# A change to a kernel

A Trainium2 kernel in raw Bass. Each change is traced through the code before it is run; then its result is given, and at the end why.

## The inputs

From the reference program:

~~~python
kernel_name = 'mk_conv_seq_d2_conv_nchw512_r2_0c22c0'
~~~

The reference program's inputs, by name, type and shape:

~~~text
x: float32 [4, 256, 32, 32]
L0_conv_Wb: float32 [256, 256]
L0_conv_Wc: float32 [256, 256]
L0_conv_Wd: float32 [256, 256]
L0_conv_gamma: float32 [1]
L1_conv_gamma: float32 [256]
L1_conv_beta: float32 [256]
L1_conv_wq: float32 [256, 256]
L1_conv_bq: float32 [256]
L1_conv_wk: float32 [256, 256]
L1_conv_bk: float32 [256]
L1_conv_wv: float32 [256, 256]
L1_conv_bv: float32 [256]
L1_conv_wp: float32 [256, 256]
L1_conv_bp: float32 [256]
~~~

## The kernel

This version passes the check below. Parts that the changes do not touch are left out, as marked.

~~~python
from contextlib import ExitStack
import concourse.bass as bass
from concourse import mybir
F32 = mybir.dt.float32
F32R = mybir.dt.float32r
F16 = mybir.dt.float16
ALU = mybir.AluOpType
ACT = mybir.ActivationFunctionType
AX_X = mybir.AxisListType.X
P = 128
IMAGES = 4
C = 256
KT = C // P
N = 1024
H = 512
NT = N // P
HEADS = 4
# ... lines 18 to 21 left out
QSCALE = HD ** -0.5
T0_IMAGE = NT
T1_IMAGE = HEADS * NT
T1_BASE = IMAGES * T0_IMAGE
LAG = 2
# ... lines 27 to 35 left out
def ends(parts):
    return [g if isinstance(g, str) else g[0] for g in parts if isinstance(g, str) or g[1] == g[2] - 1]
STEPS1 = {
# ... lines 39 to 45 left out
AV_PARTS = 4
for step in range(T1_IMAGE):
    head_half = (step // AV_PARTS - 1) % 8
    av = ("prev_" if step < AV_PARTS else "") + f"av{head_half}"
    STEPS1.setdefault(step, []).append((av, step % AV_PARTS, AV_PARTS))
PARTS1 = [g for step in range(T1_IMAGE) for g in STEPS1[step]]
LAYER1 = ends(PARTS1)
# ... lines 53 to 55 left out
DVE_TILES = 1
# ... lines 57 to 61 left out
def of_image(parts, first=False, last=False):
    def has(name):
        return not ((first and name.startswith("prev_")) or (last and name.startswith("next_"))
                    or (not first and name.startswith("first_")))
# ... lines 66 to 70 left out
def place_groups():
    last_in = {0: 0, 1: 1, 2: -2, 3: -1}
    places, bases, base = {}, {}, KT
    for stretch, (parts, times) in STRETCHES.items():
# ... lines 75 to 90 left out
class Plan:
# ... lines 92 to 94 left out
        self.base = BASES[stretch] + len(self.names) * repeat
        self.first_image = stretch == "layer0_first"
        self.first, self.last = stretch == "layer1_first", stretch == "layer1_last"
    def has(self, name):
        return name in self.names
    def number(self, name):
        return self.base + self.names.index(name)
    def bank(self, name):
        return self.places[name][0]
    def before(self, name):
# ... lines 105 to 121 left out
TRANS_CREDIT = 4
SPLIT_CREDIT = 2
GROUP_CREDIT = 6
EVAC_CREDIT = 2
FREE_CREDIT = 1
PLANE_CREDIT = 2
PROB_SCALE = 32768.0
TURN_SLOTS = 3
PLANE_SLOTS = 2
TILES_LAYER0 = IMAGES * T0_IMAGE
def turn_count(i, t):
# ... lines 133 to 140 stand in the diff
WEIGHTS = ["b", "c", "d", "q", "k", "v", "p"]
LATER_WEIGHTS = WEIGHTS[2:]
LEAD_IN = [("a0", None), ("a1", None), (None, "d"), ("a2", "q"), ("a3", "k"), (None, "v"), (None, "p")]
# ... lines 144 to 146 left out
def build(nc, x, weights, vecs, out):
    y_dram = nc.dram_tensor("y_scratch", (IMAGES, KT, P, N), F32, kind="Internal").ap()
    ctx = ExitStack()
    with ctx:
        def sb(name, shape, dt=F32, scope=ctx):
            return scope.enter_context(nc.sbuf_tensor(name, shape, dt))
        def sem(name):
            return ctx.enter_context(nc.semaphore(name))
# ... lines 155 to 170 left out
        rsum = sb("rsum", [P, 2])
# ... lines 172 to 182 left out
        pt_hi = sb("pt_hi", [P, 2, NT, H], F32R)
        pt_lo = sb("pt_lo", [P, 2, NT, H], F32R)
        prob = sb("prob", [P, 2, N])
# ... lines 186 to 204 left out
        qk = sb("qk", [P, 2, 2, H], F32R)
# ... lines 206 to 210 left out
        planes = sb("planes", [P, PLANE_SLOTS, 2, N], F16)
        turned = [sb("turned0", [P, 2, NT, P], F16), sb("turned1", [P, 2, NT, P], F16), turned_last]
        rscaled = sb("rscaled", [P, 2])
# ... lines 214 to 231 left out
        y_stored = sem("y_stored")
# ... lines 233 to 235 left out
        rsum_ready = sem("rsum_ready")
        prob_ready = sem("prob_ready")
        rscaled_ready = sem("rscaled_ready")
        low_plane = sem("low_plane")
        turned_hi = [sem(f"turned_hi{n}") for n in range(TURN_SLOTS)]
        turned_lo = [sem(f"turned_lo{n}") for n in range(TURN_SLOTS)]
        last_prob_ready = sem("last_prob_ready")
# ... lines 243 to 248 stand in the diff
        gn_chain = sem("gn_chain")
        gn_var_ready = sem("gn_var_ready")
        gn_root_ready = sem("gn_root_ready")
# ... lines 252 to 258 left out
        h_split = sem("h_split")
# ... lines 260 to 274 left out
        def h_difference(engine, c):
            k, half = c // 2, c % 2
            cols = slice(half * H, (half + 1) * H)
            engine.tensor_tensor(h_lo[:, k, cols], y_in[:, k, half, :], h_hi[:, k, cols].bitcast(F32),
                                 ALU.subtract).then_inc(h_split, 1)
# ... lines 280 to 284 left out
        def group_out(plan, name, cols=slice(0, H)):
# ... lines 286 to 289 left out
        def pt_tile(buf, t):
            return buf[:, (t // 4) % 2, :, (t % 4) * P:(t % 4 + 1) * P]
# ... lines 292 to 297 left out
        def _(sp):
            for s in (y_stored, out_stored, *qk_stacked):
                sp.sem_inc(s, FREE_CREDIT)
            for w in "bc":
                sp.dma_start(w_raw[w][:, :, :], weights[w].rearrange("(k p) c -> p k c", p=P)).then_inc(w_loaded, 16)
            def load_x(i):
                for half in range(X_HALVES):
                    cols = slice(half * H, (half + 1) * H)
                    sp.dma_start(x_raw[:, :, cols], x[i, :, :, cols].rearrange("k p n -> p k n")).then_inc(x_loaded[half], 16)
            load_x(0)
            sp.dma_start(vec[:, :], vecs).then_inc(vec_loaded, 16)
            sp.dma_start(w_later[:, :, :, :].rearrange("p w k c -> p (w k) c"),
                         weights["later"].rearrange("w p c -> p w c")).then_inc(later_loaded, 16)
            def evacuated(plan, name):
                sp.wait_ge(acc_evac, EVAC_CREDIT + plan.number(name) + 1)
            def restack(plan, name):
                r = int(name[-1])
                pair, is_k, half, slot = r // 4, r % 4 >= 2, r % 2, r % 2
                cols = slice(half * H, (half + 1) * H)
                evacuated(plan, name)
                for n in range(2):
                    head, rows = 2 * pair + n, slice(n * HD, (n + 1) * HD)
                    for u in range(2):
                        if is_k:
                            dst, src = k_st[u * HD:(u + 1) * HD, :, head, cols], qk[rows, slot, :, :]
                        else:
                            dst, src = q_st[u * HD:(u + 1) * HD, head, cols], qk[rows, slot, u, :]
                        sp.dma_start(dst.bitcast(F32), src.bitcast(F32)).then_inc(qk_stacked[slot], 16)
            def load_y(i):
                sp.dma_start(y_in[:, :, :, :], y_dram[i].rearrange("k p (a n) -> p k a n", a=2)).then_inc(y_loaded, 16)
            def turn(i, t):
                tile, slot = T0_IMAGE * i + t, t % TURN_SLOTS
                sp.wait_ge(prob_ready, tile + 1)
                freed_by = t - TURN_SLOTS if t >= TURN_SLOTS else (6, 7, 6)[t] - T0_IMAGE
                sp.wait_ge(pt_split, SPLIT_CREDIT + T0_IMAGE * i + freed_by + 1)
                sp.dma_start_transpose(turned[slot][:, 0, :, :], planes[:, t % PLANE_SLOTS, 0, :])\
                    .then_inc(turned_hi[slot], 16)
# ... lines 335 to 340 stand in the diff
            def store_y(i, a):
                sp.wait_ge(y_ready, 4 * i + a + 1)
                sp.dma_start(y_dram[i, a % 2, :, (a // 2) * H:(a // 2 + 1) * H], y_out[:, a, :]).then_inc(y_stored, 16)
            sp.wait_ge(x_split, X_HALVES)
# ... lines 345 to 357 left out
            sp.wait_ge(x_split, X_HALVES * 2)
            load_x(2)
            def first_half(i):
                turn(i, 0)
                turn(i, 1)
                sp.wait_ge(y_stored, FREE_CREDIT + 64 * i - 32)
# ... lines 364 to 368 left out
            for i in range(1, IMAGES - 1):
                first_half(i)
                turn(i, 4)
                sp.wait_ge(y_stored, FREE_CREDIT + 64 * i)
# ... lines 373 to 378 left out
                if i + 2 < IMAGES:
                    sp.wait_ge(x_split, X_HALVES * (i + 2))
# ... lines 381 to 386 left out
            sp.wait_ge(y_stored, FREE_CREDIT + 64 * (IMAGES - 1))
# ... lines 388 to 400 left out
            restack(last_plan, "next_qk5")
            def load_residual(i, half):
                sp.wait_ge(out_stored, FREE_CREDIT + 64 * i + 32 * half)
                for o in range(2):
                    sp.dma_start(y_res[:, o, :], y_dram[i, o, :, half * H:(half + 1) * H]).then_inc(yres_loaded, 16)
            def store(plan, name, i):
                n = int(name[-1])
                evacuated(plan, name)
# ... lines 409 to 435 stand in the diff
                    sp.wait_ge(last_result, KT * side + o + 1)
                    sp.dma_start(out[IMAGES - 1, o, :, H + side * SIDE:H + (side + 1) * SIDE], y_res[:, o, cols])\
                        .then_inc(out_stored, 16)
            sp.wait_ge(out_stored, FREE_CREDIT + IMAGES * 64 + 2 * 16)
        @block.gpsimd
        def _(pool):
            pool.sem_inc(o_split, FREE_CREDIT)
# ... lines 443 to 445 left out
            nc.gpsimd.affine_select(out=ident[:, :], in_=ident[:, :], compare_op=ALU.not_equal, fill=1.0,
                                    base=0, pattern=[[-1, P]], channel_multiplier=1).then_inc(consts_ready, 1)
# ... lines 448 to 454 left out
            def wait_scalar(semaphore, value):
                pool.wait_ge(semaphore, value)
                pool.sem_inc(pool_steps, 1)
            def normalise(t0, t):
                wait_scalar(rsum_ready, t0 + t + 1)
                p = prob[:, t % 2, :]
                nc.gpsimd.tensor_scalar(p, p, rsum[:, t % 2:t % 2 + 1], 1.0, ALU.mult, ALU.mult)\
                    .then_inc(prob_ready, 1)
            def high_plane(i, t):
                if t < PLANE_SLOTS:
                    pool.wait_ge(pt_split, SPLIT_CREDIT + T0_IMAGE * i + t - PLANE_SLOTS + 1)
                else:
                    before = t - PLANE_SLOTS
                    for landed in (turned_hi, turned_lo):
                        pool.wait_ge(landed[before % TURN_SLOTS], turn_count(i, before))
                wait_scalar(rsum_ready, T0_IMAGE * i + t + 1)
# ... lines 471 to 476 stand in the diff
                    wait_scalar(y_loaded, 16 * n + 16)
                    wait_scalar(gn_affine, n + 1)
                y = y_in[:, k, half, :]
                nc.gpsimd.tensor_scalar(y, y, gn_now[:, k:k + 1], gn_now[:, KT + k:KT + k + 1],
                                        ALU.mult, ALU.add).then_inc(h_full, 1)
# ... lines 482 to 484 left out
            def norm_squares(n):
                images = slice(*GN_SETS[n])
                pool.wait_ge(gn_dev_ready, n + 1)
                nc.gpsimd.tensor_tensor(gn_sqdev[:, images, :], gn_dev[:, images, :], gn_dev[:, images, :],
                                        ALU.mult).then_inc(gn_squared, 1)
# ... lines 490 to 501 left out
            with pool.Fori(1, IMAGES - 1) as i:
                for t in range(T0_IMAGE):
# ... lines 504 to 507 left out
            norm_root(0)
            high_plane(IMAGES - 1, 4)
            for c in range(4):
# ... lines 511 to 517 stand in the diff
            def pairs_of(i, names):
                for name in names:
                    if name in PAIR_ENDS:
                        pair_low(i - 1 if name == "prev_av7" else i, int(name[-1]))
# ... lines 522 to 529 stand in the diff
                        norm_root(1)
                    if not plan.last:
                        norm_step(i + 1, s)
                    if s >= PAIR_BEHIND:
                        pairs_of(i, [name for name in head_outputs(STEPS1[s - PAIR_BEHIND]) if plan.has(name)])
            image1(0)
            with pool.Fori(1, IMAGES - 1) as i:
                image1(i)
            image1(IMAGES - 1)
        @block.scalar
        def _(act):
            act.sem_inc(exp_ready, EXP_CREDIT)
# ... lines 542 to 561 stand in the diff
            def weight_high(w):
                nc.scalar.activation(flat(w_hi[w]), flat(w_raw[w]), ACT.Copy,
                                     scale=QSCALE if w == "q" else 1.0).then_inc(w_high, 1)
            def x_part_high(i, half):
                act.wait_ge(x_loaded[half], 16 * i + 16)
                cols = slice(half * H, (half + 1) * H)
                nc.scalar.activation(x_hi[:, :, cols], x_raw[:, :, cols], ACT.Copy).then_inc(x_high, 1)
            def high(dst, plan, name):
                wait_acc(plan.number(name))
                nc.scalar.activation(dst, group_out(plan, name), ACT.Copy).then_inc(acc_high, 1)
# ... lines 572 to 579 left out
            for ct in range(KT):
                wait_acc(ct)
                nc.scalar.activation(wk_hi[:, ct, :], acc[:, ct, 0:C], ACT.Copy).then_inc(acc_high, 1)
# ... lines 583 to 591 left out
            def chunk_high(plan, name, i):
                r = int(name[-1])
                act.wait_ge(qk_stacked[r % 2], FREE_CREDIT + QK_IMAGE * i + CHUNK_DMA * (r // 2))
                wait_acc(plan.number(name))
                nc.scalar.activation(qk[:, r % 2, 0, :], acc[:, plan.bank(name), :], ACT.Identity,
                                     bias=qk_bias(r), scale=1.0).then_inc(acc_high, 1)
# ... lines 598 to 602 left out
            def turned_high(i, t):
                plan = plan0(i)
                if t == 0 and not plan.first_image:
                    wait_acc(plan.base - 5)
                if t == 4 and not plan.first_image:
                    wait_acc(plan.number("prev_av3"))
                act.wait_ge(turned_hi[t % TURN_SLOTS], turn_count(i, t))
                nc.scalar.activation(pt_tile(pt_hi, t), turned[t % TURN_SLOTS][:, 0, :, :], ACT.Copy,
                                     scale=1.0 / PROB_SCALE).then_inc(pt_high, 1)
# ... lines 612 to 618 stand in the diff
                    d_high(0, D_STEPS.index(s))
                if s >= TURN_LAG:
                    turned_high(0, s - TURN_LAG)
            x_part_high(1, 0)
# ... lines 623 to 665 left out
            turned_high(IMAGES - 1, 6)
            chunk_high(last_plan, "next_qk1", 0)
            turned_high(IMAGES - 1, 7)
# ... lines 669 to 675 stand in the diff
                wait_acc(plan.number(name))
                for j in range(2):
                    ins = nc.scalar.activation(
                        v_st[:, 2 * v + j, :, 0, :],
                        acc[:, plan.bank(name), j * C:(j + 1) * C].rearrange("p (h d) -> p h d", d=HD), ACT.Copy)
                ins.then_inc(acc_high, 1)
            def output_rows(plan, name, i):
# ... lines 683 to 685 left out
                wait_acc(plan.number(name))
                if j % 2 == 0:
                    act.wait_ge(o_split, FREE_CREDIT + 4 * i + max(j // 2 - 1, 0))
                nc.scalar.activation(o_sum[rows, pair, :], acc[HD:2 * HD, plan.bank(name), :], ACT.Identity,
                                     bias=vec[rows, BV + pair:BV + pair + 1], scale=1.0).then_inc(o_part, 1)
            def pair_high(plan, name, i):
                pair = (int(name[-1]) // 2) % 2
                act.wait_ge(acc_evac, EVAC_CREDIT + plan.number(name) + 1)
                nc.scalar.activation(o_hi[:, pair, :], o_sum[:, pair, :], ACT.Copy).then_inc(o_high, 1)
# ... lines 695 to 698 left out
            def evacuate(plan, names, i):
                for name in names:
                    if not plan.has(name):
                        continue
                    if name.startswith("next_qk"):
                        chunk_high(plan, name, i + 1)
                    elif name.startswith(("qk", "first_qk")):
                        chunk_high(plan, name, i)
                    elif name.startswith("v"):
                        values_high(plan, name)
                    elif name == "prev_av7":
# ... lines 710 to 737 stand in the diff
                if not plan.last:
                    evacuate(plan, head_outputs(STEPS1[T1_IMAGE - 1]), i)
            image1(0)
            for i in range(1, IMAGES - 1):
                image1(i)
            image1(IMAGES - 1)
            for side, name in enumerate(EPILOGUE_AV):
                cols = slice(side * SIDE, (side + 1) * SIDE)
                wait_acc(plan_epilogue.number(name))
                nc.scalar.activation(o_sum[HD:2 * HD, 1, cols], acc[HD:2 * HD, plan_epilogue.bank(name), 0:SIDE],
                                     ACT.Identity, bias=vec[HD:2 * HD, BV + 1:BV + 2], scale=1.0).then_inc(o_part, 1)
                act.wait_ge(acc_evac, EVAC_CREDIT + plan_epilogue.number(name) + 1)
                nc.scalar.activation(o_hi[:, 1, cols], o_sum[:, 1, cols], ACT.Copy).then_inc(o_high, 1)
        @block.vector
        def _(dve):
            dve.sem_inc(acc_evac, EVAC_CREDIT)
            dve.sem_inc(pt_split, SPLIT_CREDIT)
            def row_max(t0, t):
                dve.wait_ge(scores_ready, t0 + t + 1)
                nc.vector.tensor_reduce(negmax[:, t % 2:t % 2 + 1], scores[:, t % 2, :], AX_X, ALU.max,
                                        negate=True).then_inc(max_ready, 1)
            def recip(t0, t):
                dve.wait_ge(exp_ready, EXP_CREDIT + t0 + t + 1)
                nc.vector.reciprocal(rsum[:, t % 2:t % 2 + 1], rowsum[:, t % 2:t % 2 + 1]).then_inc(rsum_ready, 1)
            def normalise_last(t0, t):
                dve.wait_ge(rsum_ready, t0 + t + 1)
# ... lines 764 to 772 stand in the diff
                                            pt_block(pt_hi, slot, t, h).bitcast(F32),
                                            ALU.subtract).then_inc(pt_split, 1)
            def scaled_reciprocal(i, t):
                dve.wait_ge(rsum_ready, T0_IMAGE * i + t + 1)
                nc.vector.tensor_scalar(rscaled[:, t % 2:t % 2 + 1], rsum[:, t % 2:t % 2 + 1], PROB_SCALE, None,
                                        ALU.mult).then_inc(rscaled_ready, 1)
            def plane_low(i, t):
                dve.wait_ge(rscaled_ready, T0_IMAGE * i + t + 1)
                dve.wait_ge(prob_ready, T0_IMAGE * i + t + 1)
                nc.vector.scalar_tensor_tensor(planes[:, t % PLANE_SLOTS, 1, :], prob[:, t % 2, :],
                                               rscaled[:, t % 2:t % 2 + 1], planes[:, t % PLANE_SLOTS, 0, :],
                                               ALU.mult, ALU.subtract).then_inc(low_plane, 1)
            def wait_acc(number):
                dve.wait_ge(acc_done, GROUP_CREDIT + number + 1)
# ... lines 787 to 792 left out
            def norm_channels(n):
                first, end = GN_SETS[n]
# ... lines 795 to 797 left out
            def norm_deviations(n, plan, name="gn0"):
# ... lines 799 to 801 left out
                wait_acc(plan.number(name))
# ... lines 803 to 818 left out
            def norm_affine(n):
                first, end = GN_SETS[n]
# ... lines 821 to 867 left out
            nc.vector.tensor_scalar(bq8[:, :], vec[:, BQ:BQ + 2], QSCALE, None, ALU.mult).then_inc(w_split, 1)
# ... lines 869 to 874 left out
            def chunk_low(plan, name, highs):
                r = int(name[-1])
                dve.wait_ge(acc_high, highs)
                nc.vector.scalar_tensor_tensor(qk[:, r % 2, 1, :], acc[:, plan.bank(name), :], qk_bias(r),
                                               qk[:, r % 2, 0, :].bitcast(F32),
                                               ALU.add, ALU.subtract).then_inc(acc_evac, 1)
            def result0(i, a, behind=""):
                plan, name = plan0(i + 1 if behind else i), f"{behind}av{a}"
                dve.wait_ge(res_loaded[a // 2], 32 * i + 32)
                wait_acc(plan.number(name))
                nc.vector.scalar_tensor_tensor(y_out[:, a, :], group_out(plan, name), vec[:, GAMMA:GAMMA + 1],
                                               y_out[:, a, :], ALU.mult, ALU.add).then_inc(acc_evac, 1)
            def stats(i, a, behind=""):
                plan, name = plan0(i + 1 if behind else i), f"{behind}av{a}"
                dve.wait_ge(acc_evac, EVAC_CREDIT + plan.number(name) + 1)
                col = ((i * KT + a % 2) * 2 + a // 2) * 6
                nc.vector.bn_stats(y_stats[:, bass.ds(col, 6)], y_out[:, a, :]).then_inc(y_ready, 1)
            def highs0(i, name):
# ... lines 893 to 898 stand in the diff
                recip(T0_IMAGE * i, t)
                scaled_reciprocal(i, t)
            def turned_low(i, t):
                dve.wait_ge(pt_high, T0_IMAGE * i + t + 1)
                dve.wait_ge(turned_lo[t % TURN_SLOTS], turn_count(i, t))
                nc.vector.tensor_scalar(pt_tile(pt_lo, t), turned[t % TURN_SLOTS][:, 1, :, :], 1.0 / PROB_SCALE,
                                        None, ALU.mult).then_inc(pt_split, 1)
# ... lines 906 to 1018 left out
            stats(e, 2)
            chunk_low(last_plan, "next_qk4", highs0(e, "next_qk4"))
            result0(e, 3)
# ... lines 1022 to 1028 stand in the diff
            def values_low(plan, name, highs):
                v = int(name[-1])
                dve.wait_ge(acc_high, highs)
                for j in range(2):
# ... lines 1033 to 1044 left out
            def result(plan, name, i):
                n = int(name[-1])
                o = n % 2
                wait_acc(plan.number(name))
# ... lines 1049 to 1052 left out
            def evacuate(plan, names, i, highs_before):
                for name in names:
# ... lines 1055 to 1067 left out
                    elif name.startswith("av"):
                        output_add(plan, name, i)
                    elif name.startswith("prev_out"):
                        result(plan, name, i - 1)
                    else:
                        result(plan, name, i)
            def image1(i):
# ... lines 1075 to 1082 stand in the diff
                    if s >= SUM_BEHIND and not late:
# ... lines 1084 to 1094 stand in the diff
                        dve.wait_ge(h_split, 4 * i + 4)
                        norm_next(i + 1)
                    if s == 18 and plan.first:
                        norm_affine(1)
                if not plan.last:
                    evacuate(plan, ends(STEPS1[T1_IMAGE - 1]), i, highs)
            image1(0)
# ... lines 1102 to 1104 left out
            for side, name in enumerate(EPILOGUE_AV):
                cols = slice(side * SIDE, (side + 1) * SIDE)
                dve.wait_ge(o_part, 8 * IMAGES + side)
                nc.vector.tensor_tensor(o_sum[HD:2 * HD, 1, cols], acc[0:HD, plan_epilogue.bank(name), 0:SIDE],
                                        o_sum[HD:2 * HD, 1, cols], ALU.add).then_inc(acc_evac, 1)
                dve.wait_ge(o_high, 4 * IMAGES + side)
                nc.vector.tensor_tensor(o_lo[:, 1, cols], o_sum[:, 1, cols], o_hi[:, 1, cols].bitcast(F32),
                                        ALU.subtract).then_inc(side_split, 1)
            dve.wait_ge(yres_loaded, 64 * IMAGES)
            for side, name in enumerate(EPILOGUE_OUT):
                cols = slice(side * SIDE, (side + 1) * SIDE)
                for o in range(KT):
                    dve.wait_ge(last_out, KT * side + o + 1)
# ... lines 1118 to 1121 left out
        def _(pe):
            pe.sem_inc(transposed, TRANS_CREDIT)
# ... lines 1124 to 1129 left out
            def bank_free(plan, name):
                pe.wait_ge(acc_evac, EVAC_CREDIT + plan.before(name) + 1)
            def group(plan, name, pairs, cols=slice(0, H), part=0, parts=1):
                if part == 0:
                    bank_free(plan, name)
                size = len(pairs) // parts
                ins = run(group_out(plan, name, cols), pairs[part * size:(part + 1) * size],
                          part == 0, part == parts - 1)
                if part == parts - 1:
                    ins.then_inc(acc_done, 1)
            def evacuated(number):
                pe.wait_ge(acc_evac, EVAC_CREDIT + number + 1)
# ... lines 1142 to 1154 stand in the diff
                                                  prob[:, t % 2, j * P:(j + 1) * P], ident[:, :])
                    ins.then_inc(transposed, 1)
            w = lambda name: (lambda part, k, cols: (w_hi, w_lo)[part][name][:, k, cols])
            wb, wc, wd, wq, wk, wv, wp = (w(n) for n in "bcdqkvp")
# ... lines 1159 to 1198 left out
            def norm_group(plan, name, n, src, width):
                first, end = GN_SETS[n]
# ... lines 1201 to 1297 left out
            pe.wait_ge(h_split, 4)
# ... lines 1299 to 1309 left out
            values0(e, "av3", 1, 2)
            scores1(0, T1_BASE, 0)
            chunk(last_plan, "next_qk5")
# ... lines 1313 to 1322 stand in the diff
                                   for b in range(NT) for src in (pt_hi, pt_lo)], part=part, parts=parts)
            def project_out(plan, name, i, part, parts):
                n = int(name[-1])
                if n % 2 == 0:
                    pe.wait_ge(o_split, FREE_CREDIT + 4 * i + n + (1 if part + 1 < parts else 2))
                group(plan, name, over_k(lambda part, k: wp(part, k, col(n % 2, P)),
                                         lambda part, k: (o_hi, o_lo)[part][:, k, :]), part=part, parts=parts)
            def run_groups(plan, step, i, t1):
                for g in step:
                    name, part, parts = g if not isinstance(g, str) else (g, 0, 1)
                    if not plan.has(name):
                        continue
                    if name == "next_qk0":
                        pe.wait_ge(h_split, 4 * i + 8)
# ... lines 1337 to 1339 left out
                    elif name == "first_gn1":
                        pe.wait_ge(gn_squared, 2)
                        norm_group(plan, name, 1, gn_sqdev, 1)
# ... lines 1343 to 1351 stand in the diff
                        project_out(plan, name, i - 1, part, parts)
                    else:
# ... lines 1354 to 1360 stand in the diff
            def image1(i):
                plan, t1 = plan1(i), T1_BASE + T1_IMAGE * i
                for s in range(T1_IMAGE):
                    if plan.first and s == 0:
                        run_groups(plan, STEPS1[s], i, t1)
                    if s + LAG < T1_IMAGE:
                        scores1(i, t1, s + LAG)
                    elif not plan.last:
                        scores1(i + 1, t1 + T1_IMAGE, s + LAG - T1_IMAGE)
                    groups_first = plan.last and s >= T1_IMAGE - 2 or plan.first and s == 1
                    if groups_first:
# ... lines 1372 to 1378 stand in the diff
            with pe.Fori(1, IMAGES - 1) as i:
                image1(i)
            image1(IMAGES - 1)
            side_values(0, 1, 2)
            side_values(1)
            pe.wait_ge(o_split, FREE_CREDIT + 4 * IMAGES - 1)
            for side, name in enumerate(EPILOGUE_OUT):
                pe.wait_ge(side_split, side + 1)
                for o in range(KT):
                    run(scores[:, side, o * H:o * H + SIDE],
                        over_k(lambda part, k: wp(part, k, col(o, P)),
                               lambda part, k: (o_hi, o_lo)[part][:, k, col(side, SIDE)])).then_inc(last_out, 1)
# ... lines 1391 to 1414 left out
~~~

## The check

Each version is built for the chip and then run in the instruction-level simulator with its race detector on. The run must end, and the outputs must be finite and agree with the reference within bounds. A version can fail by a data race, a semaphore race, a deadlock, NaN or inf, wrong values, a read of memory that it has not written, or a refusal by the build. The simulator fills memory that was never written with NaN and refuses most reads of bytes that still belong to an earlier tile.

## Change 1, to the kernel above

~~~diff
--- before.py
+++ after.py
@@ -133,8 +133,36 @@
     slot = t % TURN_SLOTS
     per_image = len(range(slot, T0_IMAGE, TURN_SLOTS))
     return 16 * (per_image * i + t // TURN_SLOTS + 1)
-def halves_before(t1):
-    return 2 * t1 - TILES_LAYER0
+TURNED1 = (0, 1,)
+TURNED_IMAGE = len(TURNED1) * T1_IMAGE // 4
+PASSES_IMAGE = (2 * 4 - len(TURNED1)) * T1_IMAGE // 4
+TURNS_OF_SLOT = [IMAGES * len(range(n, T0_IMAGE, TURN_SLOTS)) for n in range(2)]
+def is_turned(i, s):
+    last_half = isinstance(i, int) and i == IMAGES - 1 and s >= T1_IMAGE - 4
+    return s % 4 in TURNED1 and not last_half
+def turned_before(i, s):
+    if s < 0:
+        return TURNED_IMAGE * i
+    return TURNED_IMAGE * i + sum(is_turned(i, n) for n in range(s))
+def transposed_before(i, s):
+    if s < 0:
+        return (T1_IMAGE - TURNED_IMAGE) * i + s
+    return (T1_IMAGE - TURNED_IMAGE) * i + sum(not is_turned(i, n) for n in range(s))
+def high_order(i):
+    order = []
+    for s in range(T1_IMAGE):
+        if s >= 2 and is_turned(i, s - 2):
+            order.append((s - 2, 0))
+        if not is_turned(i, s):
+            order += [(s, 0), (s, 1)]
+    return order
+def turns1(i, s, of_this):
+    within = turned_before(0, s)
+    return 16 * (TURNS_OF_SLOT[within % 2] + TURNED_IMAGE // 2 * i + within // 2 + of_this)
+def high_number(i, s, h=0):
+    return TILES_LAYER0 + PASSES_IMAGE * i + high_order(i).index((s, h)) + 1
+def splits_before(i, s):
+    return TILES_LAYER0 + 2 * transposed_before(i, s)
 BQ, BK, BV, BP, GNW, GNB, GAMMA = 0, 2, 4, 6, 8, 10, 12
 NVEC = 13
 GN_SETS = [(0, IMAGES - 1), (IMAGES - 1, IMAGES)]
@@ -243,6 +271,7 @@
         transposed = sem("transposed")
         pt_high = sem("pt_high")
         pt_split = sem("pt_split")
+        turned_split = sem("turned_split")
         acc_done = sem("acc_done")
         acc_high = sem("acc_high")
         acc_evac = sem("acc_evac")
@@ -335,6 +364,17 @@
                 sp.wait_ge(low_plane, PLANE_CREDIT + tile + 1)
                 sp.dma_start_transpose(turned[slot][:, 1, :, :], planes[:, t % PLANE_SLOTS, 1, :])\
                     .then_inc(turned_lo[slot], 16)
+            def turn1(i, s):
+                d = turned_before(i, s)
+                slot = d % 2
+                sp.wait_ge(prob_ready, T1_BASE + T1_IMAGE * i + s + 1)
+                if d < 2:
+                    sp.wait_ge(pt_split, SPLIT_CREDIT + TILES_LAYER0 - 1 + d)
+                else:
+                    sp.wait_ge(turned_split, d - 1)
+                sp.dma_start_transpose(turned[slot][:, 0, :, :], planes[:, slot, 0, :]).then_inc(turned_hi[slot], 16)
+                sp.wait_ge(low_plane, PLANE_CREDIT + TILES_LAYER0 + d + 1)
+                sp.dma_start_transpose(turned[slot][:, 1, :, :], planes[:, slot, 1, :]).then_inc(turned_lo[slot], 16)
             def load_inputs_of(i, half):
                 for a in (2 * half, 2 * half + 1):
                     sp.dma_start(y_out[:, a, :], x[i, a % 2, :, half * H:(half + 1) * H]).then_inc(res_loaded[half], 16)
@@ -409,27 +449,32 @@
                 sp.dma_start(out[i, n % 2, :, (n // 2) * H:(n // 2 + 1) * H], y_res[:, n % 2, :]).then_inc(out_stored, 16)
             def image1(i):
                 plan = plan1(i)
-                if plan.first:
-                    restack(plan, "first_qk6")
-                    sp.wait_ge(y_stored, FREE_CREDIT + IMAGES * 64)
-                restack(plan, "qk7")
-                if not plan.last:
-                    sp.wait_ge(h_split, 4 * i + 4)
-                    load_y(i + 1)
                 if not plan.first:
-                    store(plan, "prev_out2", i - 1)
-                    store(plan, "prev_out3", i - 1)
-                load_residual(i, 0)
-                for name in plan.names:
-                    if name.startswith("next_qk"):
-                        restack(plan, name)
-                    elif name.startswith("out"):
-                        store(plan, name, i)
-                load_residual(i, 1)
-            image1(0)
-            with sp.Fori(1, IMAGES - 1) as i:
+                    load_residual(i - 1, 1)
+                for s in range(T1_IMAGE):
+                    if is_turned(i, s):
+                        turn1(i, s)
+                    if s == 3 and not plan.last:
+                        sp.wait_ge(h_split, 4 * i + 4)
+                        load_y(i + 1)
+                    if s == 15:
+                        load_residual(i, 0)
+                    for name in ends(STEPS1[s - 1]) if s > 0 else []:
+                        if not plan.has(name):
+                            continue
+                        if "qk" in name:
+                            if name == "qk7" and plan.first:
+                                sp.wait_ge(y_stored, FREE_CREDIT + IMAGES * 64)
+                            restack(plan, name)
+                        elif name.startswith("prev_out"):
+                            store(plan, name, i - 1)
+                        elif name.startswith("out"):
+                            store(plan, name, i)
+                if plan.has("next_qk6"):
+                    restack(plan, "next_qk6")
+            for i in range(IMAGES):
                 image1(i)
-            image1(IMAGES - 1)
+            load_residual(IMAGES - 1, 1)
             for side, name in enumerate(EPILOGUE_OUT):
                 cols = slice(side * SIDE, (side + 1) * SIDE)
                 for o in range(KT):
@@ -471,6 +516,19 @@
                 nc.gpsimd.tensor_scalar(planes[:, t % PLANE_SLOTS, 0, :], prob[:, t % 2, :],
                                         rsum[:, t % 2:t % 2 + 1], PROB_SCALE, ALU.mult, ALU.mult)\
                     .then_inc(prob_ready, 1)
+            def high_plane1(i, s):
+                slot = turned_before(0, s) % 2
+                for landed in (turned_hi, turned_lo):
+                    pool.wait_ge(landed[slot], turns1(i, s, 0))
+                wait_scalar(rsum_ready, T1_BASE + T1_IMAGE * i + s + 1)
+                nc.gpsimd.tensor_scalar(planes[:, slot, 0, :], prob[:, s % 2, :], rsum[:, s % 2:s % 2 + 1], PROB_SCALE,
+                                        ALU.mult, ALU.mult).then_inc(prob_ready, 1)
+            def turned_low1(i, s):
+                slot = turned_before(0, s) % 2
+                pool.wait_ge(pt_high, high_number(i, s))
+                wait_scalar(turned_lo[slot], turns1(i, s, 1))
+                nc.gpsimd.tensor_scalar(pt_tile(pt_lo, s), turned[slot][:, 1, :, :], 1.0 / PROB_SCALE, 1.0,
+                                        ALU.mult, ALU.mult).then_inc(turned_split, 1)
             def norm_chunk(n, c):
                 k, half = c // 2, c % 2
                 if c == 0:
@@ -511,7 +569,12 @@
                 norm_chunk(0, c)
             for t in range(5, T0_IMAGE):
                 high_plane(IMAGES - 1, t)
-            normalise(T1_BASE, 0)
+            def normalised(i, s):
+                if is_turned(i, s):
+                    high_plane1(i, s)
+                else:
+                    normalise(T1_BASE + T1_IMAGE * i, s)
+            normalised(0, 0)
             def pair_low(i, j):
                 pool.wait_ge(o_high, 4 * i + j // 2 + 1)
                 pair_difference(nc.gpsimd, (j // 2) % 2)
@@ -522,8 +585,13 @@
             def image1(i):
                 plan = plan1(i)
                 for s in range(T1_IMAGE):
-                    if s + 1 < T1_IMAGE - DVE_TILES or not plan.last:
-                        normalise(T1_BASE + T1_IMAGE * i, s + 1)
+                    if s + 1 < T1_IMAGE:
+                        if s + 1 < T1_IMAGE - DVE_TILES or not plan.last:
+                            normalised(i, s + 1)
+                    elif not plan.last:
+                        normalised(i + 1, 0)
+                    if s >= 1 and is_turned(i, s - 1):
+                        turned_low1(i, s - 1)
                     if plan.first and s == GN_STEP + SUM_BEHIND:
                         norm_squares(1)
                     if plan.first and s == 17:
@@ -542,20 +610,14 @@
             act.sem_inc(low_plane, PLANE_CREDIT)
             def wait_acc(number):
                 act.wait_ge(acc_done, GROUP_CREDIT + number + 1)
-            def exp(t0, t, turned_tile=False):
+            def exp(t0, t):
                 act.wait_ge(max_ready, t0 + t + 1)
-                if turned_tile:
-                    act.wait_ge(low_plane, t0 + t + 1)
-                else:
-                    act.wait_ge(transposed, TRANS_CREDIT + 2 * (t0 + t - T1_BASE) - 2)
                 nc.scalar.activation(prob[:, t % 2, :], scores[:, t % 2, :], ACT.Exp,
                                      bias=negmax[:, t % 2:t % 2 + 1], scale=1.0,
                                      accum_out=rowsum[:, t % 2:t % 2 + 1]).then_inc(exp_ready, 1)
-            def trans_high(t0, t, av_before):
-                if t % 4 == 0 and av_before is not None:
-                    wait_acc(av_before)
+            def trans_high(i, t):
                 for h in range(2):
-                    act.wait_ge(transposed, TRANS_CREDIT + 2 * (t0 + t - T1_BASE) + h + 1)
+                    act.wait_ge(transposed, TRANS_CREDIT + 2 * transposed_before(i, t) + h + 1)
                     nc.scalar.activation(pt_block(pt_hi, (t // 4) % 2, t, h),
                                          trans[:, h, :].rearrange("p (j n) -> p j n", n=P),
                                          ACT.Copy).then_inc(pt_high, 1)
@@ -612,7 +674,23 @@
             def d_high(i, n):
                 high(d_part(d_hi, n), plan0(i), f"d{n}")
             def exp0(i, s):
-                exp(T0_IMAGE * i, s, True)
+                act.wait_ge(low_plane, T0_IMAGE * i + s + 1)
+                exp(T0_IMAGE * i, s)
+            def exp1(i, s):
+                if isinstance(i, int) and i == 0 and s < 2:
+                    act.wait_ge(low_plane, PLANE_CREDIT + TILES_LAYER0 + s - 1)
+                elif s >= 2 and is_turned(i, s - 2):
+                    act.wait_ge(low_plane, PLANE_CREDIT + TILES_LAYER0 + turned_before(i, s - 2) + 1)
+                else:
+                    act.wait_ge(transposed, TRANS_CREDIT + 2 * transposed_before(i, s - 2) + 2)
+                exp(T1_BASE + T1_IMAGE * i, s)
+            def turned_high1(i, s, av_before):
+                if s % 4 == 0 and av_before is not None:
+                    wait_acc(av_before)
+                slot = turned_before(0, s) % 2
+                act.wait_ge(turned_hi[slot], turns1(i, s, 1))
+                nc.scalar.activation(pt_tile(pt_hi, s), turned[slot][:, 0, :, :], ACT.Copy,
+                                     scale=1.0 / PROB_SCALE).then_inc(pt_high, 1)
             for s in range(T0_IMAGE):
                 exp0(0, s)
                 if s in D_STEPS:
@@ -669,7 +747,7 @@
             chunk_high(last_plan, "next_qk2", 0)
             chunk_high(last_plan, "next_qk3", 0)
             chunk_high(last_plan, "next_qk4", 0)
-            exp(T1_BASE, 0, True)
+            exp1(0, 0)
             chunk_high(last_plan, "next_qk5", 0)
             def values_high(plan, name):
                 v = int(name[-1])
@@ -710,28 +788,35 @@
                         output_rows(plan, name, i - 1)
                     elif name.startswith("av"):
                         output_rows(plan, name, i)
-            exp(T1_BASE, 1, True)
+            exp1(0, 1)
             def image1(i):
                 plan, t1 = plan1(i), T1_BASE + T1_IMAGE * i
-                for s in range(T1_IMAGE):
+                def av_before(s):
                     j = s // 4
                     if j >= 2:
-                        before = plan.number(f"av{j - 2}")
-                    elif plan.first:
-                        before = None
-                    elif j == 1:
-                        before = plan.number("prev_av7")
-                    else:
-                        before = plan.base - (LAYER1[::-1].index("av6") + 1)
+                        return plan.number(f"av{j - 2}")
+                    if plan.first:
+                        return None
+                    if j == 1:
+                        return plan.number("prev_av7")
+                    return plan.base - (LAYER1[::-1].index("av6") + 1)
+                for s in range(T1_IMAGE):
                     if s >= SUM_BEHIND:
                         evacuate(plan, head_outputs(STEPS1[s - SUM_BEHIND]), i)
                     if s >= PAIR_BEHIND:
                         pairs_of(plan, STEPS1[s - PAIR_BEHIND], i)
                     if plan.last and s == T1_IMAGE - 1:
                         evacuate(plan, head_outputs(STEPS1[s]), i)
-                    trans_high(t1, s, before)
-                    if s + LAG < T1_IMAGE or not plan.last:
-                        exp(t1, s + LAG)
+                    if s >= 2 and is_turned(i, s - 2):
+                        turned_high1(i, s - 2, av_before(s - 2))
+                    if not is_turned(i, s):
+                        if s % 4 == 0:
+                            wait_acc(av_before(s))
+                        trans_high(i, s)
+                    if s + LAG < T1_IMAGE:
+                        exp1(i, s + LAG)
+                    elif not plan.last:
+                        exp1(i + 1, s + LAG - T1_IMAGE)
                     if not plan.last and s - 1 in NORM_STEPS1:
                         norm_chunk_high(i + 1, NORM_STEPS1.index(s - 1))
                     evacuate(plan, other_groups(STEPS1[s]), i)
@@ -764,9 +849,9 @@
                 p = prob[:, t % 2, :]
                 nc.vector.tensor_scalar(p, p, rsum[:, t % 2:t % 2 + 1], 1.0, ALU.mult, ALU.mult)\
                     .then_inc(last_prob_ready, 1)
-            def trans_low(t0, t):
+            def trans_low(i, t):
                 for h in range(2):
-                    dve.wait_ge(pt_high, halves_before(t0 + t) + h + 1)
+                    dve.wait_ge(pt_high, high_number(i, t, h))
                     slot = (t // 4) % 2
                     nc.vector.tensor_tensor(pt_block(pt_lo, slot, t, h),
                                             trans[:, h, :].rearrange("p (j n) -> p j n", n=P),
@@ -893,6 +978,18 @@
                 return HIGH0 + HIGH_IMAGE0 * i + plan0(i).until(name, KINDS0)
             def d_low(i, n):
                 low(d_part(d_lo, n), d_part(d_hi, n), plan0(i), f"d{n}", highs0(i, f"d{n}"))
+            def scaled_reciprocal1(i, s):
+                slot = turned_before(0, s) % 2
+                dve.wait_ge(rsum_ready, T1_BASE + T1_IMAGE * i + s + 1)
+                nc.vector.tensor_scalar(rscaled[:, slot:slot + 1], rsum[:, s % 2:s % 2 + 1], PROB_SCALE, None,
+                                        ALU.mult).then_inc(rscaled_ready, 1)
+            def plane_low1(i, s):
+                d = turned_before(i, s)
+                slot = turned_before(0, s) % 2
+                dve.wait_ge(rscaled_ready, TILES_LAYER0 + d + 1)
+                dve.wait_ge(prob_ready, T1_BASE + T1_IMAGE * i + s + 1)
+                nc.vector.scalar_tensor_tensor(planes[:, slot, 1, :], prob[:, s % 2, :], rscaled[:, slot:slot + 1],
+                                               planes[:, slot, 0, :], ALU.mult, ALU.subtract).then_inc(low_plane, 1)
             def max0(i, t):
                 row_max(T0_IMAGE * i, t)
             def recip0(i, t):
@@ -1022,7 +1119,9 @@
             row_max(T1_BASE, 0)
             stats(e, 3)
             recip(T1_BASE, 0)
+            scaled_reciprocal1(0, 0)
             row_max(T1_BASE, 1)
+            plane_low1(0, 0)
             chunk_low(last_plan, "next_qk5", highs0(e, "next_qk5"))
             dve.wait_ge(y_ready, 4 * IMAGES)
             norm_channels(1)
@@ -1075,8 +1174,11 @@
                 plan, t1 = plan1(i), T1_BASE + T1_IMAGE * i
                 highs = HIGH_LAYER0 + (0 if plan.first else 1 + HIGH_IMAGE1 * i)
                 for s in range(T1_IMAGE):
+                    behind = (i, s + 1) if s + 1 < T1_IMAGE else (i + 1, 0)
                     if s + 1 < T1_IMAGE or not plan.last:
                         recip(t1, s + 1)
+                        if is_turned(*behind):
+                            scaled_reciprocal1(*behind)
                         if plan.last and s + 1 >= T1_IMAGE - DVE_TILES:
                             normalise_last(t1, s + 1)
                     late = plan.first and s < AV_PARTS
@@ -1084,11 +1186,14 @@
                         evacuate(plan, other_groups(STEPS1[s - SUM_BEHIND]), i, highs)
                     if s + LAG < T1_IMAGE or not plan.last:
                         row_max(t1, s + LAG)
+                    if (s + 1 < T1_IMAGE or not plan.last) and is_turned(*behind):
+                        plane_low1(*behind)
                     if s >= SUM_BEHIND and late:
                         evacuate(plan, other_groups(STEPS1[s - SUM_BEHIND]), i, highs)
                     if plan.last and s == T1_IMAGE - 1:
                         evacuate(plan, head_outputs(STEPS1[s]), i, highs)
-                    trans_low(t1, s)
+                    if not is_turned(i, s):
+                        trans_low(i, s)
                     if s >= SUM_BEHIND:
                         evacuate(plan, head_outputs(STEPS1[s - SUM_BEHIND]), i, highs)
                     if s == 1 and not plan.last:
@@ -1142,13 +1247,13 @@
             def over_k(w, m):
                 return [pair for k in range(KT)
                         for pair in products((w(0, k), m(0, k)), (w(1, k), m(1, k)))]
-            def transpose_tile(t0, t, last=False):
+            def transpose_tile(i, t, last=False):
                 if last and t >= T1_IMAGE - DVE_TILES:
                     pe.wait_ge(last_prob_ready, t - (T1_IMAGE - DVE_TILES) + 1)
                 else:
-                    pe.wait_ge(prob_ready, t0 + t + 1)
+                    pe.wait_ge(prob_ready, T1_BASE + T1_IMAGE * i + t + 1)
                 for h in range(2):
-                    pe.wait_ge(pt_split, halves_before(t0 + t) + h + 1)
+                    pe.wait_ge(pt_split, SPLIT_CREDIT + splits_before(i, t) - 2 + h + 1)
                     for b in range(4):
                         j = 4 * h + b
                         ins = nc.tensor.transpose(trans[:, h, b * P:(b + 1) * P],
@@ -1313,10 +1418,11 @@
             scores1(0, T1_BASE, 1)
             def project_v(plan, name):
                 two_tiles(plan, name, int(name[-1]), h_part, wv)
-            def values(plan, name, part, parts, t1):
+            def values(plan, name, part, parts, i):
                 j = int(name[-1])
                 if part == 0:
-                    pe.wait_ge(pt_split, SPLIT_CREDIT + halves_before(t1) + 8 * (j + 1))
+                    pe.wait_ge(pt_split, SPLIT_CREDIT + splits_before(i, 4 * (j + 1)))
+                    pe.wait_ge(turned_split, turned_before(i, 4 * (j + 1)))
                 if name == "av0":
                     evacuated(plan.number(f"v{part}"))
                 group(plan, name, [(v_st[:, b, j % 4, :, :].rearrange("p v d -> p (v d)"), src[:, j % 2, b, :])
@@ -1343,9 +1449,9 @@
                     elif "qk" in name:
                         chunk(plan, name, part, parts)
                     elif name == "prev_av7":
-                        values(plan, name, part, parts, t1 - T1_IMAGE)
+                        values(plan, name, part, parts, i - 1)
                     elif name.startswith("av"):
-                        values(plan, name, part, parts, t1)
+                        values(plan, name, part, parts, i)
                     elif name.startswith("v"):
                         project_v(plan, name)
                     elif name.startswith("prev_out"):
@@ -1354,7 +1460,7 @@
                         project_out(plan, name, i, part, parts)
             def side_values(side, part=0, parts=1):
                 if part == 0:
-                    pe.wait_ge(pt_split, SPLIT_CREDIT + halves_before(T1_BASE + T1_IMAGE * IMAGES - 2 * (1 - side)))
+                    pe.wait_ge(pt_split, SPLIT_CREDIT + splits_before(IMAGES - 1, T1_IMAGE - 2 + 2 * side))
                 group(plan_epilogue, EPILOGUE_AV[side], [
                     (v_st[:, b, HEADS - 1, :, :].rearrange("p v d -> p (v d)"), src[:, 1, b, col(side, SIDE)])
                     for b in range(NT) for src in (pt_hi, pt_lo)], slice(0, SIDE), part, parts)
@@ -1372,7 +1478,8 @@
                         run_groups(plan, STEPS1[s], i, t1)
                     if plan.last and s == T1_IMAGE - 1:
                         side_values(0, 0, 2)
-                    transpose_tile(t1, s, plan.last)
+                    if not is_turned(i, s):
+                        transpose_tile(i, s, plan.last)
                     if not (plan.first and s == 0) and not groups_first:
                         run_groups(plan, STEPS1[s], i, t1)
             image1(0)
~~~

### Trace

1. Hunks, in order.
- Helpers: `TURNED1 = (0, 1,)` gives `TURNED_IMAGE` 16, `PASSES_IMAGE` 48 and `TURNS_OF_SLOT` [12, 12], with new count functions. Semaphore `turned_split` is added.
- SP: `turn1`; `image1` becomes an unrolled step loop; the second `load_residual` moves into the next image.
- Pool: `high_plane1` (planes), `turned_low1` (pt_lo), `normalised`.
- ACT: `exp0`, `exp1`, `turned_high1` (pt_hi); the `av` wait moves.
- DVE: `scaled_reciprocal1`, `plane_low1`; `trans_low` renumbered.
- PE: `transpose_tile` skipped for turned steps; `values` and `side_values` renumbered.

2. Counts. T1_IMAGE is 32. Steps 0, 1, 4, 5, … are turned, 16 an image; the last image drops 28 and 29, leaving 14. Earlier images are all regular, so the bases `TURNED_IMAGE * i` and 16 transposed tiles an image hold. A register `i` fails `isinstance`, so it counts as a regular image. The loops printed with Fori cover images 1 and 2 only. `(i+1, 0)` at i=2 is turned in either case, and `i-1` for `prev_av7` is at most 2.

3. Does `high_order` match ACT? ACT step 2 runs `turned_high1(0)` and then two halves of tile 2; step 3 runs `turned_high1(1)` and then tile 3. The list gives (0,0),(2,0),(2,1),(1,0),(3,0),(3,1), six per four steps and 48 per image. Steps 28 and 29 are flushed at 30 and 31. In the last image step 28 gives two halves. The numbers agree with `pt_high`, which stands at 32 after layer 0.

4. Transposed tiles. Tile k of layer 1 waits `pt_split` at 2+32+2k-2+h+1: 33 for tile 2 of image 0, the value the removed formula had for its first tile. Each later half of `trans` waits for the same half's previous split. `side_values` needs 16 and 18 transposed tiles of the last image, since 28 to 31 are transposed there.

5. Planes and `turned` slots. Turned number d uses slot d%2 for both. Layer 0's last plane-0 user is t=6, turned slot 0; plane 1's is t=7, turned slot 1. `high_plane1(0,0)` waits `turned_hi[0]` and `turned_lo[0]` at 192, twelve turns, which covers t=6. At s=4 it waits 208, the landing of d=0. `plane_low1` follows `prob_ready`, so it inherits those waits. For the DMA, d=0 waits `pt_split` 33 (tile 30 split) and d=1 waits 34 (tile 31). At d=2, `turned_split` must be 1, which pool raises after reading the low part and after `pt_high` showed that ACT had read the high part. Only one DMA per landing semaphore is ever in flight, so the sharing hazard the Trainium skill's DMA page describes does not arise. All transposes are issued from SP, one stream.

6. `prob`, `rsum`, `rowsum`. `exp1(0,0)` and `exp1(0,1)` wait low_plane 33 and 34, so tiles 30 and 31 are finished. `exp1(0,2)` waits 35, which is `plane_low1(0,0)`; that itself waited `prob_ready` 33, so pool and DVE have both read `prob[0]`. `exp1(0,4)` waits transposed 6, tile 2's two halves. At i=1, s=0 it waits 4+2·14+2=34, tile 30 of image 0. `rsum` is rewritten only after such an exp. `rscaled` is read and rewritten on DVE with `rscaled_ready` before the read, and the later rewrite follows an exp chain past the earlier `plane_low1`.

7. Does removing PE from the path expose pt_hi? In image 0, `av_before` is None for j=0 and j=1, and `turned_high1(0,0)` no longer waits on a transpose. Layer 0's matmuls read these bytes. ACT has, however, run `exp1(0,0)`, which waits max_ready, hence `scores1(0, T1_BASE, 0)`, which PE issues after `values0(e, "av3", 1, 2)`. The Trainium skill's TensorE page says matmuls start and complete in program order, so those reads are over. For later j, `turned_high1` at s%4==0 waits the right `av`, and transposed tiles 2 and 3 follow on ACT. Step 28 of the last image has its own `wait_acc(av_before(s))`, with av5. Pool and DVE writes to pt_lo wait `pt_high` and so inherit this.

8. Readers. `av0` waits `pt_split` 2+36 and `turned_split` 2: tiles 2 and 3 from DVE, 0 and 1 from pool. av6 of the last image waits 62 turned, which exist. Both writers are covered.

9. Deadlock around pool. At pool step 2 `turned_low1(1)` precedes `normalised(4)` at step 3. DVE step 3 blocks in `plane_low1(4)` on that. `turned_low1(1)` needs ACT step 3, after ACT's step 2 tail. That tail needs PE's groups of step 2. DVE issued `row_max(5)` before `plane_low1(4)`, and that needs `scores1(5)`, which PE issues at step 3, so PE's step 2 is over. ACT's `exp1(4)` needs tile 2 transposed, from pool's `normalise` at step 1. No cycle. The late evacuation in image 0 lies behind `plane_low1`, but also behind `row_max`, as before.

10. Lead-in: `plane_low1(0,0)` stands before `chunk_low(next_qk5)`. It needs `exp1(0,0)`, which ACT runs before its `next_qk5`, and pool's `normalised(0,0)`, which needs only layer 0's turns. SP restacks `next_qk5` before `turn1(0,0)`; nothing in `plane_low1` needs that turn.

11. SP loop. `load_y(1)` at s=3 may stand before or after the final `y_stored` wait, depending on the step of qk7, which is left out. The earlier wait for `FREE_CREDIT + 64 * (IMAGES - 1)` already covers images 0 to 2, and load_y(3) comes two images later. The h_split wait keeps y_in's readers finished. Ends of steps 0 to 30 are served in the loop, and `next_qk6` after it. `load_residual(i, 0)` at s=15 needs prev_out2 and prev_out3 stored by then; their steps are left out. The moved `load_residual(i - 1, 1)` precedes the next image's `prev_out2`, and the last is issued after the loop, so `yres_loaded` reaches 64·4.

12. Legality and values. Pool's new operands are SBUF only, tensor_scalar as in its other uses. Planes hold prob·32768, at most 32768 in fp16, and both parts are scaled back by 1/32768. `planes`, `turned0`, `turned1` and `rscaled` have the default whole-kernel scope, so layer 1 can use them.

13. Weighing. No printed line gives a fault. The riskiest new access is `turned_high1(0,0)` over layer 0's pt_hi, closed by the `scores1` → row_max → `exp1(0, 0)` chain. The residual doubt is the unseen step table under SP's new order. The forecast is a pass.

Verdict before the run: it passes the check (chance of passing: 80 in 100).

### Result

The version passed the check. It also gave the right result on a Trainium2 chip.

## Why change 1 passed

A near version deadlocked:

~~~text
DeadlockException: Deadlock detected!
simulate(): machine quiescent with 13 timeline(s) still parked — deadlock:
  The program has branches, so an instruction said to be still to come may never run.
  Core 0: ACT is stuck at I-1850 (Activation, kernel.py:687): turned_hi0 (Sem125) is 192 and must be >= 208. Everything found on this core that adds to it has run; SP I-270 (DmaTransposeAnt, kernel.py:362) is the last in program order.
  Core 0: PL is stuck at I-734 (EventSemaphore, just before kernel.py:525): pt_high (Sem133) is 32 and must be >= 33. ACT I-1850 (Activation, kernel.py:687) would add 1, but ACT is stuck at it; 193 more instructions would add to it.
[cut]
~~~

From that version to this one:

~~~diff
--- before.py
+++ after.py
@@ -450,25 +450,30 @@
             def image1(i):
                 plan = plan1(i)
-                if plan.first:
-                    restack(plan, "first_qk6")
-                    sp.wait_ge(y_stored, FREE_CREDIT + IMAGES * 64)
-                restack(plan, "qk7")
-                if not plan.last:
-                    sp.wait_ge(h_split, 4 * i + 4)
-                    load_y(i + 1)
                 if not plan.first:
-                    store(plan, "prev_out2", i - 1)
-                    store(plan, "prev_out3", i - 1)
-                load_residual(i, 0)
-                for name in plan.names:
-                    if name.startswith("next_qk"):
-                        restack(plan, name)
-                    elif name.startswith("out"):
-                        store(plan, name, i)
-                load_residual(i, 1)
-            image1(0)
-            with sp.Fori(1, IMAGES - 1) as i:
+                    load_residual(i - 1, 1)
+                for s in range(T1_IMAGE):
+                    if is_turned(i, s):
+                        turn1(i, s)
+                    if s == 3 and not plan.last:
+                        sp.wait_ge(h_split, 4 * i + 4)
+                        load_y(i + 1)
+                    if s == 15:
+                        load_residual(i, 0)
+                    for name in ends(STEPS1[s - 1]) if s > 0 else []:
+                        if not plan.has(name):
+                            continue
+                        if "qk" in name:
+                            if name == "qk7" and plan.first:
+                                sp.wait_ge(y_stored, FREE_CREDIT + IMAGES * 64)
+                            restack(plan, name)
+                        elif name.startswith("prev_out"):
+                            store(plan, name, i - 1)
+                        elif name.startswith("out"):
+                            store(plan, name, i)
+                if plan.has("next_qk6"):
+                    restack(plan, "next_qk6")
+            for i in range(IMAGES):
                 image1(i)
-            image1(IMAGES - 1)
+            load_residual(IMAGES - 1, 1)
             for side, name in enumerate(EPILOGUE_OUT):
                 cols = slice(side * SIDE, (side + 1) * SIDE)
~~~

The easiest break is in the new hand-off through SP. `turned_high1` on ACT waits `turned_hi[slot]` for `turns1(i, s, 1)`. For image 0, step 0 that is 16·(12+0+0+1) = 208. Layer 0 leaves 16·12 = 192 on slot 0, so one more transpose is needed, and only `turn1` issues it.

The line that supplies it is `if is_turned(i, s): turn1(i, s)` inside SP's step loop, with `for i in range(IMAGES)` replacing the single-image calls and `sp.Fori`. The near version's SP `image1` never calls `turn1`. Its message fits exactly: `turned_hi0` is 192 and must be >= 208, with SP I-270 the last instruction that adds to it. The stuck ACT I-1850 is likely `turned_high1(0, 0)`. Pool's wait for `pt_high` at 33, with 32 present, is likely `turned_low1(0, 0)`: `high_number(0, 0)` is 32+0+1. It follows from ACT's stall.

The call's place in the loop also matters. Each step's turn precedes the restacks and stores that end in the step before, so the transposes do not queue behind a whole image of SP waits. Such a queue was not run in the versions shown.

The rule comes from the code and the message: a wait is met only if some queue issues enough increments.

The trace in hindsight. The forecast was right. Steps 2, 3, 5 and 8 carry it: the counts raised and awaited on `pt_high`, `turned_hi`, `turned_lo`, `pt_split` and the one new semaphore, `turned_split`, agree. One statement is false. Step 10 says `normalised(0,0)` "needs only layer 0's turns"; `high_plane1` also waits `rsum_ready` at 33, raised by `recip(T1_BASE, 0)`, which stands earlier on DVE, so its conclusion stands. Step 9 walked the cycle through pool, DVE, ACT and PE without SP. Step 10 names `turn1(0,0)` only in passing, and no step checked that SP calls `turn1` for every turned step, which is what the near version lacked. Step 11 rested on left-out step positions of qk7, prev_out2 and prev_out3. The pass settles that doubt for the simulator's schedule, and the chip run gave the right result.

To carry over. When a change routes data through a DMA issued by another queue, check that this queue calls the new helper for every step whose landing count the consumers wait for, starting with the first count above what the old code leaves.
